# A change to a kernel

A Trainium2 kernel in Tile for eight cores. Each change is traced through the code before it is run; then its result is given, and at the end why.

## The inputs

From the reference program:

~~~python
kernel_name = 'mk_decoder_postln_d1_seqx_r4_29e252'
~~~

The reference program's inputs, by name, type and shape, before any split over the cores:

~~~text
x: bfloat16 [16, 256, 512]
ctx_2048: bfloat16 [16, 256, 512]
L0_attn_Wq: bfloat16 [512, 512]
L0_attn_bq: bfloat16 [512]
L0_attn_Wk: bfloat16 [512, 512]
L0_attn_bk: bfloat16 [512]
L0_attn_Wv: bfloat16 [512, 512]
L0_attn_bv: bfloat16 [512]
L0_attn_Wo: bfloat16 [512, 512]
L0_attn_bo: bfloat16 [512]
L0_xattn_time_decay: bfloat16 [512]
L0_xattn_time_first: bfloat16 [512]
L0_ffn_W_gate: bfloat16 [16, 512]
L0_ffn_W_qkv: bfloat16 [1536, 512]
~~~

## The kernel

This version passes the check below.

~~~python
from concourse import mybir
import concourse.bass as bass
BF = mybir.dt.bfloat16
F32 = mybir.dt.float32
U32 = mybir.dt.uint32
AF = mybir.ActivationFunctionType
ALU = mybir.AluOpType
AX = mybir.AxisListType
ALL = ("core_a", "core_b", "hbm")
H = 16
D = 32
SCALE = 1.0 / (32.0 ** 0.5)
NEG = -30000.0
EPS = 1e-5
LAG = 14
def input_shard_spec():
    return {"x": (ALL, None, None), "ctx_2048": (ALL, None, None)}
def kernel(tc, ins, outs):
    nc = tc.nc
    out = outs[0]
    x2d = ins["x"][:, :, :].rearrange("b s c -> (b s) c")
    c2d = ins["ctx_2048"][:, :, :].rearrange("b s c -> (b s) c")
    with (
        tc.sbuf_pool(name="const", bufs=1) as cp,
        tc.sbuf_pool(name="work", bufs=2) as wp,
        tc.psum_pool(name="ps_s", bufs=2) as ps_s,
        tc.psum_pool(name="ps_m", bufs=2) as ps_m,
        tc.psum_pool(name="ps_o", bufs=1) as ps_o,
        tc.psum_pool(name="ps_t", bufs=1) as ps_t,
    ):
        nc.scalar.preload_act_table_set("natural_log_exp_and_others")
        vecs = cp.tile([16, 128], BF, name="vecs")
        for i, nm in enumerate(("L0_attn_bq", "L0_attn_bk", "L0_xattn_time_decay", "L0_xattn_time_first")):
            nc.gpsimd.dma_start(out=vecs[4 * i:4 * i + 4, :], in_=ins[nm][:].rearrange("(j p) -> j p", p=128))
        brow = cp.tile([1, 2, 512], BF, name="brow")
        nc.gpsimd.dma_start(out=brow[0:1, 0, :], in_=ins["L0_attn_bv"][:].unsqueeze(0))
        nc.gpsimd.dma_start(out=brow[0:1, 1, :], in_=ins["L0_attn_bo"][:].unsqueeze(0))
        xTb = []
        wT = {}
        for b in range(2):
            xTb.append(cp.tile([128, 4, 256], BF, name=f"xT{b}"))
        for nm in ("Wq", "Wk", "Wv", "Wo"):
            wT[nm] = cp.tile([128, 4, 512], BF, name=nm)
        nc.sync.dma_start_transpose(xTb[0][:], x2d[0:256, :])
        nc.sync.dma_start_transpose(wT["Wq"][:], ins["L0_attn_Wq"][:, :])
        nc.sync.dma_start_transpose(wT["Wk"][:], ins["L0_attn_Wk"][:, :])
        nc.sync.dma_start_transpose(wT["Wv"][:], ins["L0_attn_Wv"][:, :])
        nc.sync.dma_start_transpose(xTb[1][:], x2d[256:512, :])
        nc.sync.dma_start_transpose(wT["Wo"][:], ins["L0_attn_Wo"][:, :])
        xtok = cp.tile([128, 4, 512], BF, name="xtok")
        nc.sync.dma_start(out=xtok[:], in_=x2d.rearrange("(t p) c -> p t c", p=128))
        ctxT = cp.tile([128, 4, 512], BF, name="ctxT")
        nc.sync.dma_start_transpose(ctxT[:], c2d)
        wgT = cp.tile([128, 4, 16], BF, name="wgT")
        nc.sync.dma_start_transpose(wgT[:], ins["L0_ffn_W_gate"][:, :])
        w2T = cp.tile([128, 4, 1536], BF, name="w2T")
        nc.sync.dma_start_transpose(w2T[:], ins["L0_ffn_W_qkv"][:, :])
        identf = cp.tile([128, 128], F32, name="identf")
        nc.gpsimd.memset(identf[:], 1.0)
        nc.gpsimd.affine_select(out=identf[:], in_=identf[:], pattern=[[-1, 128]], compare_op=ALU.is_equal,
                                fill=0.0, base=0, channel_multiplier=1)
        ident = cp.tile([128, 128], BF, name="ident")
        nc.gpsimd.tensor_copy(ident[:], identf[:])
        maskn = cp.tile([128, 128], BF, name="maskn")
        nc.gpsimd.memset(maskn[:], 0.0)
        nc.gpsimd.affine_select(out=maskn[:], in_=maskn[:], pattern=[[1, 128]], compare_op=ALU.is_ge,
                                fill=NEG, base=0, channel_multiplier=-1)
        maskq = cp.tile([128, 128], BF, name="maskq")
        nc.gpsimd.memset(maskq[:], 0.0)
        nc.gpsimd.affine_select(out=maskq[:], in_=maskq[:], pattern=[[-1, 128]], compare_op=ALU.is_ge,
                                fill=NEG, base=0, channel_multiplier=1)
        onesr = cp.tile([1, 128], BF, name="onesr")
        nc.vector.memset(onesr[:], 1.0)
        iota16 = cp.tile([128, 16], F32, name="iota16")
        nc.gpsimd.iota(iota16[:], pattern=[[1, 16]], base=0, channel_multiplier=0,
                       allow_small_or_imprecise_dtypes=True)
        mhalf = cp.tile([128, 1], F32, name="mhalf")
        nc.vector.memset(mhalf[:], -0.5)
        esel = cp.tile([128, 4, 128], BF, name="esel")
        for r in range(4):
            nc.vector.tensor_copy(esel[32 * r:32 * r + 32, :, :],
                                  ident[32 * r:32 * r + 32, 32 * r:32 * r + 4].unsqueeze(2).to_broadcast([32, 4, 128]))
        mcat = [cp.tile([128, 4, 32], BF, name=f"mcat{i}") for i in range(4)]
        for m in mcat:
            nc.gpsimd.memset(m[:], 0.0)
        vps = ps_t.tile([128, 16], BF, name="vps", tag="tp")
        nc.tensor.transpose(vps[:], vecs[:], ident[0:16, 0:16])
        vcol = cp.tile([128, 16], F32, name="vcol")
        nc.vector.tensor_copy(vcol[:], vps[:])
        ew = cp.tile([128, 4], F32, name="ew")
        nc.scalar.activation(ew[:], vcol[:, 8:12], AF.Exp)
        nc.scalar.activation(ew[:], ew[:], AF.Exp, scale=-1.0)
        cu = cp.tile([128, 2, 4], F32, name="cu")
        nc.vector.tensor_scalar(cu[:, 0, :], vcol[:, 12:16], -1.0, 0.0, ALU.mult, ALU.min)
        nc.vector.tensor_scalar(cu[:, 1, :], vcol[:, 12:16], 0.0, None, ALU.min)
        nc.scalar.activation(cu[:], cu[:], AF.Exp)
        diagu = cp.tile([128, 2, 4, 128], BF, name="diagu")
        for i in range(2):
            for j in range(4):
                nc.gpsimd.tensor_scalar(diagu[:, i, j, :], identf[:], cu[:, i, j:j + 1], None, ALU.mult)
        ewt = cp.tile([128, 4, 129], F32, name="ewt")
        nc.gpsimd.memset(ewt[:], 0.0)
        for j in range(4):
            nc.gpsimd.tensor_scalar(ewt[:, j, 1:129], ewt[:, j, 1:129], ew[:, j:j + 1], None, ALU.add)
        v_aug = [cp.tile([128, H, D + 1], BF, name=f"v_aug{i}") for i in range(4)]
        v2_aug = [cp.tile([128, D + 1], BF, name=f"v2_aug{i}") for i in range(4)]
        for i in range(4):
            nc.gpsimd.memset(v_aug[i][:, :, D:D + 1], 1.0)
            nc.gpsimd.memset(v2_aug[i][:, D:D + 1], 1.0)
        mine = [cp.tile([128, 512], BF, name=f"mine{i}") for i in range(4)]
        every = [cp.tile([128, 8, 512], BF, name=f"every{i}") for i in range(4)]
        qT = [cp.tile([128, 4, 256], BF, name=f"qT{b}") for b in range(2)]
        kT = [cp.tile([128, 4, 256], BF, name=f"kT{b}") for b in range(2)]
        ksT = [cp.tile([128, 256], BF, name=f"ksT{b}") for b in range(2)]
        stA = [cp.tile([128, 4, 129], BF, name=f"stA{i}") for i in range(4)]
        stB = [cp.tile([128, 4, 129], BF, name=f"stB{i}") for i in range(4)]
        def layernorm(src, dst):
            st = wp.tile([128, 6], F32, name="st")
            nc.vector.bn_stats(st[:], src)
            mv = wp.tile([128, 2], F32, name="mv")
            nc.vector.bn_aggr(mv[:], st[:])
            rs = wp.tile([128, 1], F32, name="rs")
            nc.gpsimd.tensor_scalar(rs[:], mv[:, 1:2], EPS, None, ALU.add)
            nc.gpsimd.tensor_tensor(rs[:], rs[:], mhalf[:], ALU.pow)
            nb = wp.tile([128, 1], F32, name="nb")
            nc.gpsimd.tensor_scalar(nb[:], mv[:, 0:1], rs[:], -1.0, ALU.mult, ALU.mult)
            nc.scalar.activation(dst, src, AF.Identity, bias=nb[:], scale=rs[:])
        def attention(b, t, kT_, q_fn, vsel, shared, dst, tagp):
            def ksl(r, j, lo, n):
                return kT_[32 * r:32 * r + 32, lo:lo + n] if shared else kT_[32 * r:32 * r + 32, j, lo:lo + n]
            mc = mcat[2 * t + b]
            for rp in range(2):
                for jh in range(t + 1):
                    nj = 4 // (t + 1)
                    nk = 128 * (t + 1)
                    sq = ps_s.tile([128, 2, nj, nk], F32, name="sq", tag="s")
                    for jj in range(nj):
                        for r2 in range(2):
                            r = 2 * rp + r2
                            j = nj * jh + jj
                            nc.tensor.matmul(sq[:, r2, jj, :], lhsT=q_fn(r, j),
                                             rhs=ksl(r, j, 0, nk), start=(jj == 0), stop=False)
                    for r2 in range(2):
                        nc.tensor.matmul(sq[:, r2, :, 128 * t:128 * t + 128], lhsT=ident[:],
                                         rhs=maskq[:].unsqueeze(1).to_broadcast([128, nj, 128]),
                                         start=False, stop=True)
                    nc.vector.tensor_reduce(mc[:, 2 * rp:2 * rp + 2, nj * jh:nj * jh + nj], sq[:], axis=AX.X,
                                            op=ALU.max, negate=True)
                    yield
            mps = ps_t.tile([128, 128], BF, name="mps", tag="tp")
            nc.tensor.transpose(mps[:], mc[:].rearrange("p r j -> p (r j)"), ident[:])
            mT = wp.tile([128, 128], BF, name="mT", tag="mT" + tagp)
            nc.scalar.activation(mT[:], mps[:], AF.Copy)
            yield
            for rp in range(2):
                ops = ps_o.tile([128, 8, D + 1], F32, name="ops", tag="ops")
                pts = []
                for kt in range(t + 1):
                    s = ps_s.tile([128, 2, 4, 128], F32, name="s", tag="s")
                    diag = kt == t
                    if diag:
                        for r2 in range(2):
                            nc.tensor.matmul(s[:, r2, :, :], lhsT=ident[:],
                                             rhs=maskn[:].unsqueeze(1).to_broadcast([128, 4, 128]),
                                             start=True, stop=False)
                    for j in range(4):
                        for r2 in range(2):
                            r = 2 * rp + r2
                            rs_ = slice(32 * r, 32 * r + 32)
                            nc.tensor.matmul(s[:, r2, j, :], lhsT=esel[rs_, j, :], rhs=mT[rs_, :],
                                             start=(not diag and j == 0), stop=False)
                    for j in range(4):
                        for r2 in range(2):
                            r = 2 * rp + r2
                            nc.tensor.matmul(s[:, r2, j, :], lhsT=ksl(r, j, 128 * kt, 128),
                                             rhs=q_fn(r, j), start=False, stop=(j == 3))
                    pt = wp.tile([128, 2, 4, 128], BF, name="pt", tag="pt", bufs=6)
                    nc.scalar.activation(pt[:], s[:], AF.Exp, scale=SCALE)
                    pts.append(pt)
                    yield
                for r2 in range(2):
                    for j in range(4):
                        h = 4 * j + 2 * rp + r2
                        for kt in range(t + 1):
                            nc.tensor.matmul(ops[:, 4 * r2 + j, :], lhsT=pts[kt][:, r2, j, :],
                                             rhs=vsel(2 * b + kt, h),
                                             start=(kt == 0), stop=(kt == t))
                rec = wp.tile([128, 8], F32, name="rec")
                nc.vector.reciprocal(rec[:], ops[:, :, D])
                dv = dst.rearrange("p (j r d) -> p r j d", r=4, d=D)
                nc.vector.tensor_tensor(
                    dv[:, 2 * rp:2 * rp + 2, :, :],
                    ops[:, :, 0:D].rearrange("p (r j) d -> p r j d", r=2),
                    rec[:].rearrange("p (r j) -> p r j", r=2).unsqueeze(3).to_broadcast([128, 2, 4, D]), ALU.mult)
                yield
        def transpose_tile(src):
            tp = ps_t.tile([128, 4, 128], BF, name="tp", tag="tp")
            for j in range(4):
                nc.tensor.transpose(tp[:, j, :], src[:, 128 * j:128 * j + 128], ident[:])
            return tp
        def proj(b):
            for wi, (nm, dst) in enumerate((("Wq", qT[b]), ("Wk", kT[b]))):
                for jp in range(2):
                    mm = ps_m.tile([128, 2, 256], F32, name="mm", tag="mm")
                    for j2 in range(2):
                        j = 2 * jp + j2
                        for cb in range(4):
                            nc.tensor.matmul(mm[:, j2, :], lhsT=wT[nm][:, cb, 128 * j:128 * j + 128],
                                             rhs=xTb[b][:, cb, :], start=(cb == 0), stop=(cb == 3))
                    if wi == 0:
                        nc.vector.tensor_tensor(dst[:, 2 * jp:2 * jp + 2, :], mm[:],
                                                vcol[:, 2 * jp:2 * jp + 2].unsqueeze(2).to_broadcast([128, 2, 256]),
                                                ALU.add)
                    else:
                        for j2 in range(2):
                            j = 2 * jp + j2
                            nc.scalar.activation(dst[:, j, :], mm[:, j2, :], AF.Identity, bias=vcol[:, 4 + j:5 + j])
                    yield
            for t in range(2):
                mm = ps_m.tile([128, 512], F32, name="mmv", tag="mm")
                nc.tensor.matmul(mm[:], lhsT=onesr[:], rhs=brow[:, 0, :], start=True, stop=False)
                for cb in range(4):
                    nc.tensor.matmul(mm[:], lhsT=xTb[b][:, cb, 128 * t:128 * t + 128], rhs=wT["Wv"][:, cb, :],
                                     start=False, stop=(cb == 3))
                nc.scalar.activation(v_aug[2 * b + t][:, :, 0:D], mm[:].rearrange("p (h d) -> p h d", d=D), AF.Copy)
                yield
        def unit(b, t, cc):
            bt = 2 * b + t
            ts = slice(128 * t, 128 * t + 128)
            o_n = wp.tile([128, 512], BF, name="o_n")
            yield from attention(b, t, kT[b], lambda r, j: qT[b][32 * r:32 * r + 32, j, ts],
                                 lambda i, h: v_aug[i][:, h, :], False, o_n[:], "a")
            oT = wp.tile([128, 4, 128], BF, name="oT")
            tp = transpose_tile(o_n)
            nc.scalar.activation(oT[:], tp[:], AF.Copy)
            yield
            mm = ps_m.tile([128, 512], F32, name="mmo", tag="mm")
            nc.tensor.matmul(mm[:], lhsT=ident[:], rhs=xtok[:, bt, :], start=True, stop=False)
            nc.tensor.matmul(mm[:], lhsT=onesr[:], rhs=brow[:, 1, :], start=False, stop=False)
            for cb in range(4):
                nc.tensor.matmul(mm[:], lhsT=oT[:, cb, :], rhs=wT["Wo"][:, cb, :], start=False, stop=(cb == 3))
            x1 = wp.tile([128, 512], BF, name="x1", bufs=3)
            layernorm(mm[:], x1[:])
            yield
            ek = wp.tile([128, 4, 129], BF, name="ek")
            ekv = wp.tile([128, 4, 129], BF, name="ekv")
            if t == 0:
                nc.gpsimd.memset(ek[:, :, 0:1], 0.0)
                nc.gpsimd.memset(ekv[:, :, 0:1], 0.0)
            else:
                nc.gpsimd.tensor_copy(ek[:, :, 0:1], stB[bt - 1][:, :, 128:129])
                nc.gpsimd.tensor_copy(ekv[:, :, 0:1], stA[bt - 1][:, :, 128:129])
            tp = transpose_tile(x1)
            nc.scalar.activation(ek[:, :, 1:129], tp[:], AF.Exp)
            yield
            nc.vector.tensor_tensor(ekv[:, :, 1:129], ek[:, :, 1:129], ctxT[:, :, 128 * bt:128 * bt + 128], ALU.mult)
            for (src, dst) in ((ek, stB[bt]), (ekv, stA[bt])):
                nc.vector.tensor_tensor_scan(dst[:].rearrange("p a b -> p (a b)"),
                                             ewt[:].rearrange("p a b -> p (a b)"),
                                             src[:].rearrange("p a b -> p (a b)"), 0.0, ALU.mult, ALU.add)
                if t == 0:
                    nc.gpsimd.tensor_copy(dst[:, :, 0:1], src[:, :, 1:2])
                yield
            den = ps_m.tile([128, 512], F32, name="den", tag="mm")
            num = ps_m.tile([128, 512], F32, name="num", tag="mm")
            for (dst, st_, cur) in ((den, stB[bt], ek), (num, stA[bt], ekv)):
                for cb in range(4):
                    cs = slice(128 * cb, 128 * cb + 128)
                    nc.tensor.matmul(dst[:, cs], lhsT=st_[:, cb, 0:128], rhs=diagu[:, 0, cb, :], start=True, stop=False)
                    nc.tensor.matmul(dst[:, cs], lhsT=cur[:, cb, 1:129], rhs=diagu[:, 1, cb, :], start=False, stop=True)
            rd = wp.tile([128, 512], F32, name="rd")
            nc.scalar.activation(rd[:], den[:], AF.Ln)
            nc.scalar.activation(rd[:], rd[:], AF.Exp, scale=-1.0)
            yy = wp.tile([128, 512], F32, name="yy")
            nc.vector.tensor_tensor(yy[:], num[:], rd[:], ALU.mult)
            nc.gpsimd.tensor_tensor(yy[:], yy[:], x1[:], ALU.add)
            x2 = wp.tile([128, 512], BF, name="x2", bufs=3)
            layernorm(yy[:], x2[:])
            yield
            x2T = wp.tile([128, 4, 128], BF, name="x2T")
            tp = transpose_tile(x2)
            nc.scalar.activation(x2T[:], tp[:], AF.Copy)
            yield
            lg = ps_t.tile([128, 16], F32, name="lg", tag="tp")
            for cb in range(4):
                nc.tensor.matmul(lg[:], lhsT=x2T[:, cb, :], rhs=wgT[:, cb, :], start=(cb == 0), stop=(cb == 3))
            lgs = wp.tile([128, 16], F32, name="lgs")
            nc.vector.tensor_copy(lgs[:], lg[:])
            mx = wp.tile([128, 8], F32, name="mx")
            nc.vector.max(mx[:], lgs[:])
            mi = wp.tile([128, 8], U32, name="mi")
            nc.vector.max_index(mi[:], mx[:], lgs[:])
            mif = wp.tile([128, 1], F32, name="mif")
            nc.vector.tensor_copy(mif[:], mi[:, 0:1])
            nmx = wp.tile([128, 1], F32, name="nmx")
            nc.gpsimd.tensor_scalar(nmx[:], mx[:, 0:1], -1.0, None, ALU.mult)
            ind = wp.tile([128, 16], F32, name="ind")
            nc.vector.tensor_scalar(ind[:], iota16[:], mif[:], None, ALU.is_equal)
            eg = wp.tile([128, 16], F32, name="eg")
            zs = wp.tile([128, 1], F32, name="zs")
            nc.scalar.activation(eg[:], lgs[:], AF.Exp, bias=nmx[:], accum_out=zs[:])
            top1 = wp.tile([128, 1], F32, name="top1")
            nc.vector.reciprocal(top1[:], zs[:])
            indb = ind[:].unsqueeze(2).to_broadcast([128, H, D])
            yield
            sel = wp.tile([128, 2, H, D], BF, name="sel")
            for which in range(2):
                mm = ps_m.tile([128, 512], F32, name="mkv", tag="mm")
                for cb in range(4):
                    nc.tensor.matmul(mm[:], lhsT=x2T[:, cb, :],
                                     rhs=w2T[:, cb, 512 + 512 * which:1024 + 512 * which],
                                     start=(cb == 0), stop=(cb == 3))
                nc.vector.tensor_tensor(sel[:, which, :, :], mm[:].rearrange("p (h d) -> p h d", d=D), indb, ALU.mult)
                yield
            q2T = wp.tile([128, 4, 128], BF, name="q2T")
            mm = ps_m.tile([128, 4, 128], F32, name="mm2", tag="mm")
            for j in range(4):
                for cb in range(4):
                    nc.tensor.matmul(mm[:, j, :], lhsT=w2T[:, cb, 128 * j:128 * j + 128], rhs=x2T[:, cb, :],
                                     start=(cb == 0), stop=(cb == 3))
            nc.scalar.activation(q2T[:], mm[:], AF.Copy)
            yield
            kvp = ps_t.tile([128, 2, D], F32, name="kvp", tag="tp")
            for h in range(H):
                nc.tensor.matmul(kvp[:], lhsT=ident[:], rhs=sel[:, :, h, :], start=(h == 0), stop=(h == H - 1))
            ks4 = wp.tile([128, 4, D], BF, name="ks4")
            nc.scalar.activation(ks4[:], kvp[:, 0, :].unsqueeze(1).to_broadcast([128, 4, D]), AF.Copy)
            nc.vector.tensor_scalar(v2_aug[bt][:, 0:D], kvp[:, 1, :], top1[:], None, ALU.mult)
            kp = ps_t.tile([128, 128], BF, name="kp", tag="tp")
            nc.tensor.transpose(kp[:], ks4[:].rearrange("p r d -> p (r d)"), ident[:])
            nc.vector.tensor_copy(ksT[b][:, ts], kp[:])
            yield
            y2 = wp.tile([128, 512], BF, name="y2")
            yield from attention(b, t, ksT[b], lambda r, j: q2T[32 * r:32 * r + 32, j, :],
                                 lambda i, h: v2_aug[i][:], True, y2[:], "b")
            r3 = wp.tile([128, 512], F32, name="r3")
            nc.gpsimd.tensor_tensor(r3[:], y2[:], x2[:], ALU.add)
            layernorm(r3[:], mine[bt][:])
            yield
            sem = cc.sems[bt]
            inc = cc.remote_dma_broadcast_einops(every[bt][:], mine[bt][:], remote_sem=sem, repeat="R p f -> S p R f")
            cc.wait_inc(sem, inc, acquire=[every[bt][:]])
            nc.sync.dma_start(
                out=out[:, :, :].rearrange("(r b) (t p) c -> b t p r c", r=8, t=2)[b, t], in_=every[bt][:])
            yield
        with tc.collective(replica_groups=[list(range(8))], shared_outs=[e[:] for e in every], sems=4) as cc:
            def chain(*gs):
                for g in gs:
                    yield from g
            queue = [chain(proj(0), unit(0, 0, cc)), chain(proj(1), unit(1, 0, cc)), unit(0, 1, cc), unit(1, 1, cc)]
            active = []
            steps = 0
            while queue or active:
                if queue and (not active or steps >= LAG):
                    active.append(queue.pop(0))
                    steps = 0
                for g in list(active):
                    try:
                        next(g)
                    except StopIteration:
                        active.remove(g)
                steps += 1
~~~

## The check

Each version is built for the chip and then run in the instruction-level simulator with its race detector on. The run must end, and the outputs must be finite and agree with the reference within bounds. A version can fail by a data race, a semaphore race, a deadlock, NaN or inf, wrong values, a read of memory that it has not written, or a refusal by the build. The simulator fills memory that was never written with NaN and refuses most reads of bytes that still belong to an earlier tile. Tile gives a tile its slot at its first write; tiles of one tag take their slots in the order in which the code first writes them, while other ready work may be reordered; a deadlock over slots is found when the kernel is built.

## Change 1, to the kernel above

~~~diff
--- before.py
+++ after.py
@@ -87,6 +87,8 @@
         nc.tensor.transpose(vps[:], vecs[:], ident[0:16, 0:16])
         vcol = cp.tile([128, 16], F32, name="vcol")
         nc.vector.tensor_copy(vcol[:], vps[:])
+        bqs = cp.tile([128, 4], F32, name="bqs")
+        nc.vector.tensor_scalar(bqs[:], vcol[:, 0:4], SCALE, None, ALU.mult)
         ew = cp.tile([128, 4], F32, name="ew")
         nc.scalar.activation(ew[:], vcol[:, 8:12], AF.Exp)
         nc.scalar.activation(ew[:], ew[:], AF.Exp, scale=-1.0)
@@ -102,10 +104,9 @@
         nc.gpsimd.memset(ewt[:], 0.0)
         for j in range(4):
             nc.gpsimd.tensor_scalar(ewt[:, j, 1:129], ewt[:, j, 1:129], ew[:, j:j + 1], None, ALU.add)
-        v_aug = [cp.tile([128, H, D + 1], BF, name=f"v_aug{i}") for i in range(4)]
+        v_aug = [cp.tile([128, H, D], BF, name=f"v_aug{i}") for i in range(4)]
         v2_aug = [cp.tile([128, D + 1], BF, name=f"v2_aug{i}") for i in range(4)]
         for i in range(4):
-            nc.gpsimd.memset(v_aug[i][:, :, D:D + 1], 1.0)
             nc.gpsimd.memset(v2_aug[i][:, D:D + 1], 1.0)
         mine = [cp.tile([128, 512], BF, name=f"mine{i}") for i in range(4)]
         every = [cp.tile([128, 8, 512], BF, name=f"every{i}") for i in range(4)]
@@ -193,6 +194,66 @@
                     ops[:, :, 0:D].rearrange("p (r j) d -> p r j d", r=2),
                     rec[:].rearrange("p (r j) -> p r j", r=2).unsqueeze(3).to_broadcast([128, 2, 4, D]), ALU.mult)
                 yield
+        def attention1(b, t, dst):
+            nj = 4 // (t + 1)
+            nk = 128 * (t + 1)
+            ts = slice(128 * t, 128 * t + 128)
+            negm = wp.tile([128, 16], F32, name="negm")
+            sums = wp.tile([128, 16], F32, name="sums")
+            ops = ps_o.tile([128, 16, D], F32, name="ops1", tag="ops")
+            pts = []
+            for jh in range(t + 1):
+                for rp in range(2):
+                    sq = ps_s.tile([128, 2, nj, nk], F32, name="sq", tag="s")
+                    for jj in range(nj):
+                        for r2 in range(2):
+                            rs_ = slice(64 * rp + 32 * r2, 64 * rp + 32 * r2 + 32)
+                            j = nj * jh + jj
+                            nc.tensor.matmul(sq[:, r2, jj, :], lhsT=qT[b][rs_, j, ts], rhs=kT[b][rs_, j, 0:nk],
+                                             start=(jj == 0), stop=False)
+                    for r2 in range(2):
+                        nc.tensor.matmul(sq[:, r2, :, ts], lhsT=ident[:],
+                                         rhs=maskq[:].unsqueeze(1).to_broadcast([128, nj, 128]),
+                                         start=False, stop=True)
+                    yield
+                    o = 8 * rp + 2 * nj * jh if t == 0 else 8 * rp + 4 * jh
+                    nc.vector.tensor_reduce(negm[:, o:o + 2 * nj].rearrange("p (r j) -> p r j", r=2), sq[:],
+                                            axis=AX.X, op=ALU.max, negate=True)
+                    p = wp.tile([128, 2, nj, nk], BF, name="p", tag="p", bufs=6)
+                    for r2 in range(2):
+                        for jj in range(nj):
+                            i = o + nj * r2 + jj
+                            nc.scalar.activation(p[:, r2, jj, :], sq[:, r2, jj, :], AF.Exp, bias=negm[:, i:i + 1],
+                                                 accum_out=sums[:, i:i + 1])
+                    pt = wp.tile([128, 2 * nj, t + 1, 128], BF, name="pt1", tag="pt1", bufs=6)
+                    nc.sync.dma_start_transpose(pt[:].rearrange("p a t q -> p (a t) q"),
+                                                p[:].rearrange("p r j k -> p (r j k)"))
+                    pts.append((pt, jh, rp, o))
+                    yield
+            rec = wp.tile([128, 16], F32, name="rec1")
+            nc.vector.reciprocal(rec[:], sums[:])
+            for (pt, jh, rp, o) in pts:
+                for r2 in range(2):
+                    for jj in range(nj):
+                        h = 4 * (nj * jh + jj) + 2 * rp + r2
+                        for kt in range(t + 1):
+                            nc.tensor.matmul(ops[:, o + nj * r2 + jj, :], lhsT=pt[:, nj * r2 + jj, kt, :],
+                                             rhs=v_aug[2 * b + kt][:, h, :], start=(kt == 0), stop=(kt == t))
+                yield
+            if t == 0:
+                src = ops[:].rearrange("p (r j) d -> p r j d", r=4)
+                rv = rec[:].rearrange("p (r j) -> p r j", r=4)
+                dv = dst.rearrange("p (j r d) -> p r j d", r=4, d=D)
+                nc.vector.tensor_tensor(dv, src, rv.unsqueeze(3).to_broadcast([128, 4, 4, D]), ALU.mult)
+            else:
+                for rp in range(2):
+                    src = ops[:, 8 * rp:8 * rp + 8, :].rearrange("p (a r c) d -> p a r c d", a=2, r=2)
+                    rv = rec[:, 8 * rp:8 * rp + 8].rearrange("p (a r c) -> p a r c", a=2, r=2)
+                    dv = dst.rearrange("p (a c r d) -> p a r c d", a=2, c=2, r=4)[:, :, 2 * rp:2 * rp + 2]
+                    for a in range(2):
+                        nc.vector.tensor_tensor(dv[:, a], src[:, a],
+                                                rv[:, a].unsqueeze(3).to_broadcast([128, 2, 2, D]), ALU.mult)
+            yield
         def transpose_tile(src):
             tp = ps_t.tile([128, 4, 128], BF, name="tp", tag="tp")
             for j in range(4):
@@ -208,9 +269,9 @@
                             nc.tensor.matmul(mm[:, j2, :], lhsT=wT[nm][:, cb, 128 * j:128 * j + 128],
                                              rhs=xTb[b][:, cb, :], start=(cb == 0), stop=(cb == 3))
                     if wi == 0:
-                        nc.vector.tensor_tensor(dst[:, 2 * jp:2 * jp + 2, :], mm[:],
-                                                vcol[:, 2 * jp:2 * jp + 2].unsqueeze(2).to_broadcast([128, 2, 256]),
-                                                ALU.add)
+                        nc.vector.scalar_tensor_tensor(dst[:, 2 * jp:2 * jp + 2, :], mm[:], SCALE,
+                                                       bqs[:, 2 * jp:2 * jp + 2].unsqueeze(2).to_broadcast([128, 2, 256]),
+                                                       ALU.mult, ALU.add)
                     else:
                         for j2 in range(2):
                             j = 2 * jp + j2
@@ -222,14 +283,13 @@
                 for cb in range(4):
                     nc.tensor.matmul(mm[:], lhsT=xTb[b][:, cb, 128 * t:128 * t + 128], rhs=wT["Wv"][:, cb, :],
                                      start=False, stop=(cb == 3))
-                nc.scalar.activation(v_aug[2 * b + t][:, :, 0:D], mm[:].rearrange("p (h d) -> p h d", d=D), AF.Copy)
+                nc.scalar.activation(v_aug[2 * b + t][:], mm[:].rearrange("p (h d) -> p h d", d=D), AF.Copy)
                 yield
         def unit(b, t, cc):
             bt = 2 * b + t
             ts = slice(128 * t, 128 * t + 128)
             o_n = wp.tile([128, 512], BF, name="o_n")
-            yield from attention(b, t, kT[b], lambda r, j: qT[b][32 * r:32 * r + 32, j, ts],
-                                 lambda i, h: v_aug[i][:, h, :], False, o_n[:], "a")
+            yield from attention1(b, t, o_n[:])
             oT = wp.tile([128, 4, 128], BF, name="oT")
             tp = transpose_tile(o_n)
             nc.scalar.activation(oT[:], tp[:], AF.Copy)
~~~

### Trace

1. The hunks in order.
 - `bqs` [128,4] F32: new const tile, filled from `vcol[:, 0:4]`.
 - `v_aug` shrinks from [128,16,33] to [128,16,32], and its ones-column memset goes.
 - New `attention1`: tiles `negm`, `sums`, `rec1` (2 slots each), `p` and `pt1` (6 each), PSUM `sq` under tag `s`, `ops1` under tag `ops`, and SBUF to SBUF transposing DMAs on sync.
 - `proj`: the q evacuation becomes `scalar_tensor_tensor` with SCALE.
 - `proj`: the v evacuation writes all of `v_aug`.
 - `unit`: the first attention call becomes `attention1`.

2. `bqs` is written from `vcol` just after `vcol` is filled, and columns 0:4 are bq. The q evacuation computes mm·SCALE + bq·SCALE, so q carries the scale once. `mm` is the only PSUM tensor input; `bqs` is in SBUF and both start at partition 0. Does another reader expect unscaled `qT`? Only the first attention read it. The second uses `q2T` and keeps `scale=SCALE` in its own exp. Closed.

3. `v_aug` without the ones column: the v copy fills all 16×32 elements, and `attention1` reads `[:, h, :]`, 32 wide. The surviving `attention` reads `ops[:, :, D]`, but its values now come only from `v2_aug`, whose column D is still memset. No unwritten byte is read.

4. Space. PSUM `sq` at t=0 is 2·4·128·4 = 4096 B, at t=1 2·2·256·4 = 4096 B: two banks, two slots, four banks. `ops1` is 16·32·4 = 2048 B, exactly one bank. With `ps_m` 2, `ps_o` 1 and `ps_t` 1 the total stays 8 banks. In SBUF, const is about 110 KB and work about 50 KB. `p` and `pt1` add 2048·6 each, about 24.6 KB. Near 185 KB against about 208 KiB usable: it fits.

5. Scores. For t=0, `jh`=0 and `rp` is 0 or 1; `rs_` is 0:32, 32:64, then 64:96, 96:128. Each r2 plane occupies one full bank, since nj·nk·4 = 2048 B. The first `jj` starts and clears that bank; later `jj` find clear bits and overwrite; the mask matmul then adds on `ts`. For t=1 columns 0:128 take no mask and 128:256 take the triangular mask, as causal order requires. Do two row tiles share a bank? r2=0 and r2=1 write different banks. The `ident` matmul spans all rows, overlaps the row group just used, and depends on the same bytes; the Trainium skill's measured collision concerns row tiles of one tiling mode.

6. Softmax indices. t=0: o=8rp, i=8rp+4·r2+jj. t=1: o=8rp+4jh, i=8rp+4jh+2·r2+jj, which covers 0..15 once. The `negm` slice has 2nj columns viewed as (r j), matching `sq` reduced over X. Each `negm` column is written before its exp reads it, and each exp writes one fp32 `sums` column by `accum_out`. The masked entries are near −30000 and give 0; every row keeps its diagonal, so a sum is at least about 1 and the reciprocal is finite.

7. Transpose. In the loads, `xTb[128,4,256]` from [256,512] shows out[p, j, s] = in[s, 128j+p]. Source `p` is [128,1024], so eight blocks result. For t=1 a source column is (r, j, k) with k = 128·kt + k', so the block number is (2r+j)·2+kt, which is the (a t) index of `pt` [128,4,2,128]. For t=0 the block is 4r+j. Dtype is two bytes, 128 partitions, destination SBUF, issued from sync: the Trainium skill's DMA page allows each of these.

8. Does a transpose collide with the remote broadcast? Counting yields, `unit(0,0)` with its proj takes about 34 steps, while `unit(0,1)` enters at 28, so new transposes surround the first send. The DMA page warns of a hang when transposes overlap remote writes. Tile serializes transposes against remote-DMA sends, so a core does not send while it transposes. The hang condition needs a core or SEngine cycle with sends under way beside transposes, and separating the sends breaks it. All transposes are on sync, so there is a single transposing stream.

9. Can that serialization or the sync queue stall across cores? An output store on sync waits for all eight sends of its bt. Those sends depend on work earlier in the common program, not on transposes queued behind the store. All cores run the same order, so no cycle appears.

10. Slots of `ops`, one buffer. `ops1` is first written at the first PV step, then yields before the next entry of `pts`. Another unit in the second attention may write `ops` in between in code order. Is that a cycle? The later `ops` waits for release of `ops1`. What remains for `ops1` is the matmuls on the other `pts` and the final multiplies; every tile they need (`pt1`, `rec1`, `v_aug`, `o_n`) has its request no later than this, apart from `o_n`. `o_n` is first written by the final multiply, so its slot must be examined.

11. `o_n` has two slots, and an earlier `o_n` is released after its `transpose_tile`, which needs the single `tp` slot. Starts are 14 steps apart and `attention1` takes 7 steps for t=0 (after 6 of proj) or 13 for t=1, so the earlier unit's `o_n` transpose lies before the next unit's PV in code. No holder waits on `ops`. Ready work may be reordered past the blocked `ops`, so `ops1` completes.

12. Slots of `s`. `sq` is now held across one yield, since the reduce follows it. Other units take and finish an `s` tile within a step, so at most one held plus one transient exist: two slots. `pts` for t=1 needs four `pt1` slots of six. `negm` and `sums` see little overlap with two slots. No cycle.

13. PV and output. lhsT [k, q] times v [k, 32] lands at column group i. At t=1 kt=0 starts and kt=1 adds directly after, before the next group's start clears the bank's bits; finished groups keep their data. Head h = 4j+r. Output t=0: i=4r+j viewed (r j) into (j r d). Output t=1: (a r c) = (jh, r2, jj) into (a c r d), with j=2a+c. Both match, and `rec` uses the same indices.

14. PSUM access: the reduce and the exps touch the same `sq`, ordered through `negm`; Tile orders engines on one bank. `ops1` is read only by the final multiply, after its matmuls.

15. Nothing traced fails. The riskiest new accesses are `ops1` held over yields in a single slot, closed by its remaining work needing no slot held behind it, and the transposes near the broadcast, closed by Tile's serialization. The forecast is a pass, with residual risk of a hang.

Verdict before the run: it passes the check (chance of passing: 77 in 100).

### Result

The version failed with a data race.

~~~text
   bass_rust.RaceCondition: Serialization hazard on a cycle of cores: each core sends the next a remote DMA, all can be in flight at once, and on each core one crossbar transpose can be in flight together with the DMA that arrives and the one it sends.
   core 0 > core 1: I-238 (complete once core 1's semaphore $255 >= 12); core 1's transpose I-322 (complete once core 1's semaphore $116 >= 32)
   core 1 > core 0: I-238 (complete once core 0's semaphore $255 >= 10); core 0's transpose I-322 (complete once core 0's semaphore $116 >= 32)
~~~

## Trying a fix

The message puts remote DMA I-238 of cores 0 and 1, each towards the other (complete at core 1's `$255` >= 12, core 0's >= 10), in flight beside transpose I-322 on each core (own `$116` >= 32). From entering `tc.collective` to the first `dma_start_transpose(pt[:]...)` the code writes 70 instructions and 13 tiles. The numbers differ by 84, so I-238 is likely the collective's entry signal, not a data send. Step 8 weighed only data sends. The change's new transposes follow the entry; the sender's local ordering does not show that its write has landed at a peer. A repair must put every transpose before this core's first remote write. Delaying only the data sends would leave the entry signal exposed, so the entry itself moves behind the last `attention1` transpose.

~~~diff
--- before.py
+++ after.py
@@ -195,4 +195,6 @@
                     rec[:].rearrange("p (r j) -> p r j", r=2).unsqueeze(3).to_broadcast([128, 2, 4, D]), ALU.mult)
                 yield
+        turned = []
+        opened = []
         def attention1(b, t, dst):
             nj = 4 // (t + 1)
@@ -231,4 +233,5 @@
                     pts.append((pt, jh, rp, o))
                     yield
+            turned.append((b, t))
             rec = wp.tile([128, 16], F32, name="rec1")
             nc.vector.reciprocal(rec[:], sums[:])
@@ -286,5 +289,5 @@
                 nc.scalar.activation(v_aug[2 * b + t][:], mm[:].rearrange("p (h d) -> p h d", d=D), AF.Copy)
                 yield
-        def unit(b, t, cc):
+        def unit(b, t):
             bt = 2 * b + t
             ts = slice(128 * t, 128 * t + 128)
@@ -398,4 +401,7 @@
             layernorm(r3[:], mine[bt][:])
             yield
+            while not opened:
+                yield
+            cc = opened[0]
             sem = cc.sems[bt]
             inc = cc.remote_dma_broadcast_einops(every[bt][:], mine[bt][:], remote_sem=sem, repeat="R p f -> S p R f")
@@ -404,12 +410,12 @@
                 out=out[:, :, :].rearrange("(r b) (t p) c -> b t p r c", r=8, t=2)[b, t], in_=every[bt][:])
             yield
-        with tc.collective(replica_groups=[list(range(8))], shared_outs=[e[:] for e in every], sems=4) as cc:
-            def chain(*gs):
-                for g in gs:
-                    yield from g
-            queue = [chain(proj(0), unit(0, 0, cc)), chain(proj(1), unit(1, 0, cc)), unit(0, 1, cc), unit(1, 1, cc)]
-            active = []
+        def chain(*gs):
+            for g in gs:
+                yield from g
+        queue = [chain(proj(0), unit(0, 0)), chain(proj(1), unit(1, 0)), unit(0, 1), unit(1, 1)]
+        active = []
+        def drive(pending):
             steps = 0
-            while queue or active:
+            while (queue or active) and pending():
                 if queue and (not active or steps >= LAG):
                     active.append(queue.pop(0))
@@ -421,2 +427,6 @@
                         active.remove(g)
                 steps += 1
+        drive(lambda: len(turned) < 4)
+        with tc.collective(replica_groups=[list(range(8))], shared_outs=[e[:] for e in every], sems=4) as cc:
+            opened.append(cc)
+            drive(lambda: True)
~~~

All twelve `attention1` transposes now precede the collective's entry and its broadcasts. Tile makes a remote send wait for earlier transposes, as the passing kernel relied on for its loads, so no core sends while it transposes and no cycle closes. A unit that waits on `opened` needs no work slot, `mine` and `every` are separate per unit, and the space is unchanged. What remains is a fault that the first one hid: a slot deadlock around `ops`, or wrong values. Chance of passing: 80 in 100.

The patched version passed the check.

The pass confirms that moving the collective's entry behind the twelve transposes cures the fault in the simulator; the patched version was not run on a chip. It does not confirm that I-238 is the entry signal: entry and broadcasts moved together, and neither was tested alone. Nor must every transpose come before the first remote write: the Trainium skill's hang guide reports the opposite order, with the remote traffic finished before the transposes start, as bit-exact too. The transposes stay. Given up: `unit(0, 0)` reaches its broadcast at step 33 and now waits until step 50 is traced.

## Why change 1 failed

The rule is the Trainium skill's hang guide: it reports a hard DMA hang on trn2 for crossbar transposes beside remote writes that a core sends and receives, semaphore writes included, and asks to keep them apart. Before the change, only the loads used crossbar transposes, all traced before the collective. With it, all twelve `attention1` transposes were traced behind the collective's entry, six of them also behind the first broadcast.

The trace in hindsight. Step 8 went wrong. It counted about right: 33 yields precede the broadcast, with transposes on both sides. It then closed on "Tile serializes transposes against remote-DMA sends, so a core does not send while it transposes" and "separating the sends breaks it". It assumed that a local order covers a send until it lands at the peer, and it looked at the broadcasts alone, not at what entering `tc.collective` may send. No printed line ordered the new transposes traced ahead of the first broadcast against the landing of what the entry sends.

Step 15 repeats the same closure and names a hang as the residual risk, where the detector reports a race. Steps 9 to 12 concern stalls and slots; the failing run reported none, and the patched version passed with the pools of `attention1` unchanged.

To carry over. When a change adds crossbar transposes to a kernel whose cores write to each other, check for each transpose what orders it against the writes that arrive from peers and against the landing of its own core's remote writes, the collective's entry included, not only against the local issue of the broadcasts.
